# A change to a kernel

A Trainium2 kernel in Tile for eight cores. Each change is traced through the code before it is run; then its result is given, and at the end why.

## The inputs

From the reference program:

~~~python
kernel_name = 'mk_xattn_ffn_d2_seqx_r4_59702d'
~~~

The reference program's inputs, by name, type and shape, before any split over the cores:

~~~text
x: bfloat16 [16, 256, 256]
ctx_1024: bfloat16 [16, 77, 256]
L0_xattn_W_q: bfloat16 [256, 1024]
L0_xattn_W_k: bfloat16 [256, 64]
L0_xattn_W_v: bfloat16 [256, 64]
L0_xattn_W_o: bfloat16 [1024, 256]
L0_ffn_w1: bfloat16 [256, 1024]
L0_ffn_b1: bfloat16 [1024]
L0_ffn_w2: bfloat16 [1024, 256]
L0_ffn_b2: bfloat16 [256]
L1_xattn_w_q: bfloat16 [256, 256]
L1_xattn_w_kv: bfloat16 [256, 512]
L1_xattn_w_proj: bfloat16 [256, 256]
L1_xattn_w_rel: bfloat16 [1, 16]
L1_ffn_ln_gamma: bfloat16 [256]
L1_ffn_ln_beta: bfloat16 [256]
L1_ffn_mu: bfloat16 [256, 16, 16]
L1_ffn_scale: bfloat16 [1]
L1_ffn_w1: bfloat16 [16, 256, 64]
L1_ffn_b1: bfloat16 [16, 64]
L1_ffn_w2: bfloat16 [16, 64, 256]
L1_ffn_b2: bfloat16 [16, 256]
~~~

## The kernel

This version passes the check below. Lines that stand in the diff are not repeated here, as marked.

~~~python
import concourse.bass as bass
from concourse import mybir
F32 = mybir.dt.float32
BF = mybir.dt.bfloat16
ACT = mybir.ActivationFunctionType
ALU = mybir.AluOpType
AX = mybir.AxisListType
def input_shard_spec():
    ax = ("core_a", "core_b", "hbm")
    return {"x": (ax, None, None), "ctx_1024": (ax, None, None)}
def kernel(tc, ins, outs):
    nc = tc.nc
    V, S, G, T = nc.vector, nc.scalar, nc.gpsimd, nc.tensor
    out = outs[0]
    K = 77
    with (
        tc.sbuf_pool(name="w", bufs=1) as wp,
        tc.sbuf_pool(name="a", bufs=1) as ap_,
        tc.sbuf_pool(name="p", bufs=3) as pp,
        tc.sbuf_pool(name="s", bufs=4) as sp,
        tc.sbuf_pool(name="p1", bufs=8) as p1,
        tc.sbuf_pool(name="f", bufs=2) as fp,
        tc.psum_pool(name="sc", bufs=2) as ps_sc,
        tc.psum_pool(name="g", bufs=4) as ps_g,
    ):
        def W(shape, dt, name):
            return wp.tile(shape, dt, name=name)
        x_in = W([128, 2, 2, 256], BF, "x_in")
        ctx = W([128, 2, 256], BF, "ctx")
        wk = W([128, 2, 2, 64], BF, "wk")
        wv = W([128, 2, 64], BF, "wv")
        wq = W([128, 2, 1024], BF, "wq")
        wo = W([128, 8, 256], BF, "wo")
        f1 = W([128, 2, 1024], BF, "f1")
        f2 = W([128, 8, 256], BF, "f2")
        fb1 = W([128, 8], BF, "fb1")
        fb2 = W([128, 256], BF, "fb2")
        q1 = W([128, 2, 256], BF, "q1")
        kv1 = W([128, 2, 512], BF, "kv1")
        pj1 = W([128, 2, 256], BF, "pj1")
        wrel = W([128, 16], BF, "wrel")
        gam = W([128, 256], BF, "gam")
        bet = W([128, 256], BF, "bet")
        mu = W([128, 2, 256], BF, "mu")
# ... lines 45 to 51 stand in the diff
        nc.sync.dma_start(out=x_in[:, 1], in_=ins["x"][1].rearrange("(t p) d -> p t d", p=128))
        wk_src = ins["L0_xattn_W_k"].rearrange("(c p) d -> p c d", p=128)
        nc.scalar.dma_start(out=wk[:, :, 0, :], in_=wk_src)
        nc.scalar.dma_start(out=wk[:, :, 1, :], in_=wk_src)
        nc.sync.dma_start(out=wq[:], in_=ins["L0_xattn_W_q"].rearrange("(c p) d -> p c d", p=128))
        nc.sync.dma_start(out=wv[:], in_=ins["L0_xattn_W_v"].rearrange("(c p) d -> p c d", p=128))
        nc.sync.dma_start(out=wo[:], in_=ins["L0_xattn_W_o"].rearrange("(c p) d -> p c d", p=128))
        nc.sync.dma_start(out=f1[:], in_=ins["L0_ffn_w1"].rearrange("(c p) d -> p c d", p=128))
        nc.sync.dma_start(out=f2[:], in_=ins["L0_ffn_w2"].rearrange("(c p) d -> p c d", p=128))
        nc.sync.dma_start(out=fb1[:], in_=ins["L0_ffn_b1"].rearrange("(c p) -> p c", p=128))
        nc.sync.dma_start(out=fb2[:], in_=ins["L0_ffn_b2"][:].partition_broadcast(128))
        nc.sync.dma_start(out=kv1[:], in_=ins["L1_xattn_w_kv"].rearrange("(c p) d -> p c d", p=128))
        nc.sync.dma_start(out=q1[:], in_=ins["L1_xattn_w_q"].rearrange("(c p) d -> p c d", p=128))
        nc.sync.dma_start(out=wrel[:], in_=ins["L1_xattn_w_rel"][0].partition_broadcast(128))
        nc.sync.dma_start(out=pj1[:], in_=ins["L1_xattn_w_proj"].rearrange("(c p) d -> p c d", p=128))
        nc.sync.dma_start(out=mu[:], in_=ins["L1_ffn_mu"].rearrange("(c p) e s -> p c (e s)", p=128))
        nc.sync.dma_start(out=gam[:], in_=ins["L1_ffn_ln_gamma"][:].partition_broadcast(128))
        nc.sync.dma_start(out=bet[:], in_=ins["L1_ffn_ln_beta"][:].partition_broadcast(128))
        nc.sync.dma_start(out=scl[:], in_=ins["L1_ffn_scale"][:].partition_broadcast(128))
        for c in range(2):
            nc.sync.dma_start(
                out=m1[:, c].rearrange("p j e h -> p (j e) h"),
# ... lines 74 to 80 stand in the diff
                in_=ins["L1_ffn_b2"][c * 8:(c + 1) * 8, :].unsqueeze(1).to_broadcast([8, 16, 256]),
            )
        ident = W([128, 128], BF, "ident")
# ... lines 84 to 95 stand in the diff
        V.memset(ones[:], 1.0)
        negk = W([128, 1], F32, "negk")
        G.iota(negk[:], pattern=[[0, 1]], base=0, channel_multiplier=-1,
# ... lines 99 to 120 stand in the diff
            for c in range(2):
                T.transpose(pt[:, b * 2 + c, 0:K], ctx[0:K, b, c * 128:(c + 1) * 128], ident[0:K, 0:K])
        V.tensor_copy(ctxT[:].rearrange("p b c k -> p (b c) k"), pt[:, :, 0:K])
        pk = ps_g.tile([128, 2, 256], F32, name="g")
# ... lines 125 to 133 stand in the diff
                T.matmul(pv[0:K, b, 0:64], ctxT[:, b, c, :], wv[:, c, :], start=(c == 0), stop=(c == 1))
        V.tensor_copy(v1[0:K, :, 0:64], pv[0:K, :, 0:64])
        def ctx_l1():
            ekw = chk[:, 128:144]
            V.memset(ekw, 1.0)
            S.activation(out=chk[:, 144:145], in_=sclf[:], func=ACT.Exp)
            S.activation(out=ekw[0:K], in_=wrel[0:K], func=ACT.Exp, scale=negk[0:K])
            V.tensor_copy(vr[0:K, :, :, 16], ekw[0:K].unsqueeze(1).to_broadcast([K, 2, 16]))
            kT1 = W([128, 2, 2, K], BF, "kT1")
            for c in range(2):
                pk1 = ps_g.tile([128, 2, 256], F32, name="g")
                for cc in range(2):
                    T.matmul(pk1[:, :, 0:K], kv1[:, cc, c * 128:(c + 1) * 128], ctxT[:, :, cc, :],
                             start=(cc == 0), stop=(cc == 1))
# ... lines 148 to 155 stand in the diff
                    T.matmul(pv1[0:K, b, :], ctxT[:, b, c, :], kv1[:, c, 256:512], start=(c == 0), stop=(c == 1))
            V.tensor_copy(vrs[0:K, :, :, 0:16], pv1[0:K].rearrange("p b (h d) -> p b h d", h=16))
# ... lines 158 to 164 stand in the diff
            pn = ps_g.tile([128, 2], F32, name="g")
            for m in range(2):
                for c in range(2):
# ... lines 168 to 185 stand in the diff
                for c in range(2):
                    T.transpose(pt[:, c, t * 128:(t + 1) * 128], src[:, t, c * 128:(c + 1) * 128], ident[:])
            V.tensor_copy(dstT[:], pt[:])
        def layernormT(x, b):
            mv, rs = stats(x)
            xn = sp.tile([128, 2, 256], BF, name="xn")
# ... lines 192 to 199 stand in the diff
            V.reduce_max(out=mx[:], in_=sc[:], axis=AX.X)
            V.tensor_tensor(out=sc[:], in0=sc[:], in1=mx[:].unsqueeze(2).to_broadcast([128, 4, K]), op=ALU.subtract)
            S.activation(out=sc[:], in_=sc[:], func=ACT.Exp)
            sm = fp.tile([128, 4], F32, name="ssm")
            V.reduce_sum(out=sm[:], in_=sc[:], axis=AX.X)
            V.reciprocal(sm[:], sm[:])
            pn = fp.tile([128, 4, K], BF, name="spn")
            V.tensor_tensor(out=pn[:], in0=sc[:], in1=sm[:].unsqueeze(2).to_broadcast([128, 4, K]), op=ALU.mult)
            ptt = ps_g.tile([128, 4, 128], BF, name="g")
            for h in range(4):
                T.transpose(ptt[0:K, h], pn[:, h], ident[:])
            V.tensor_copy(P[0:K, :, t * 128:(t + 1) * 128], ptt[0:K])
        flip = [0]
        def evac(dst, src):
            flip[0] ^= 1
            if flip[0]:
                V.tensor_copy(dst, src)
# ... lines 217 to 223 stand in the diff
                for m in range(4):
                    for c in range(2):
                        T.matmul(pq[:, m], wq[:, c, (g * 4 + m) * 128:(g * 4 + m + 1) * 128], xnT[:, c],
# ... lines 227 to 260 stand in the diff
                    else:
                        o = b * 32 + (qd * 2 + j) * 4
                        rd = chk[:, o:o + 4].rearrange("p (t h) -> p t h", t=2)
                    V.reciprocal(rd, po[:, :, :, 64])
                    on = pp.tile([128, 2, 2, 64], BF, name="on")
                    V.tensor_tensor(out=on[:], in0=po[:, :, :, 0:64],
                                    in1=rd.unsqueeze(3).to_broadcast([128, 2, 2, 64]), op=ALU.mult)
                    for t in range(2):
# ... lines 269 to 283 stand in the diff
            for g in range(2):
                ph = ps_sc.tile([128, 4, 256], F32, name="sc")
                for m in range(4):
                    for c in range(2):
                        T.matmul(ph[:, m], f1[:, c, (g * 4 + m) * 128:(g * 4 + m + 1) * 128], xnT[:, c],
# ... lines 289 to 333 stand in the diff
                else:
                    o = 64 + b * 32 + t * 16
                    rd = chk[:, o:o + 16]
# ... lines 337 to 458 stand in the diff
        V.tensor_copy(fb1f[:], fb1[:])
        sclf = W([128, 1], F32, "sclf")
        V.tensor_copy(sclf[:], scl[:])
        every = [W([128, 8, 512], BF, f"every{b}") for b in range(2)]
        evf = W([128, 8, 2], BF, "evf")
        ov = out.rearrange("(r b) (t p) d -> b p r t d", b=2, p=128)
        def verdict():
            cl = W([128, 145], F32, "chkc")
            V.tensor_scalar(out=cl[:], in0=chk[:], scalar1=1e-12, scalar2=1e12, op0=ALU.max, op1=ALU.min)
            V.tensor_tensor(out=cl[:], in0=cl[:], in1=chk[:], op=ALU.is_equal)
            cnt = W([128, 1], BF, "chkn")
            with nc.allow_low_precision("counts up to 145 are exact in bf16"):
                V.reduce_sum(out=cnt[:], in_=cl[:], axis=AX.X)
            pc = ps_g.tile([128, 1], F32, name="g")
            T.matmul(pc[:], ones[:], cnt[:], start=True, stop=True)
            mine = W([128, 2], BF, "mine")
            V.tensor_scalar(out=mine[:], in0=pc[:].to_broadcast([128, 2]), scalar1=128 * 145 - 0.5, scalar2=None,
                            op0=ALU.is_lt)
            return mine
        def send(cc, b, y):
            cc.remote_dma_broadcast_einops(every[b][:], y[:].rearrange("p t d -> p (t d)"),
                                           remote_sem=cc.sems[b], repeat="R p f -> S p R f")
            cc.wait_inc(cc.sems[b], 16, acquire=[every[b][:]])
        def store(b):
# ... lines 483 to 500 stand in the diff
        V.tensor_copy(badi[:], bad[:])
        for b in range(2):
            store(b)
        flag = nc.values_load(badi[0:1, 0:1], min_val=0, max_val=1)
        with tc.If(flag > 0):
# ... lines 506 to 517 stand in the diff
~~~

## The check

Each version is built for the chip and then run in the instruction-level simulator with its race detector on. The run must end, and the outputs must be finite and agree with the reference within bounds. A version can fail by a data race, a semaphore race, a deadlock, NaN or inf, wrong values, a read of memory that it has not written, or a refusal by the build. The simulator fills memory that was never written with NaN and refuses most reads of bytes that still belong to an earlier tile. Tile gives a tile its slot at its first write; tiles of one tag take their slots in the order in which the code first writes them, while other ready work may be reordered; a deadlock over slots is found when the kernel is built.

## Change 1, to the kernel above

~~~diff
--- before.py
+++ after.py
@@ -45,7 +45,7 @@
         scl = W([128, 1], BF, "scl")
         m1 = W([128, 2, 8, 2, 64], BF, "m1")
         m2 = W([128, 8, 256], BF, "m2")
-        mb1 = W([128, 8], BF, "mb1")
+        mb1 = W([8, 128], BF, "mb1")
         mb2 = W([128, 2, 256], BF, "mb2")
         nc.sync.dma_start(out=x_in[:, 0], in_=ins["x"][0].rearrange("(t p) d -> p t d", p=128))
         nc.scalar.dma_start(out=ctx[0:K], in_=ins["ctx_1024"].rearrange("b k d -> k b d"))
@@ -74,7 +74,7 @@
                 in_=ins["L1_ffn_w1"][:, c * 128:(c + 1) * 128, :].rearrange("e p h -> p e h"),
             )
         nc.sync.dma_start(out=m2[:], in_=ins["L1_ffn_w2"].rearrange("(j e) h d -> (e h) j d", e=2))
-        nc.sync.dma_start(out=mb1[:], in_=ins["L1_ffn_b1"].rearrange("(j e) h -> (e h) j", e=2))
+        nc.sync.dma_start(out=mb1[:], in_=ins["L1_ffn_b1"].rearrange("(j e) h -> j (e h)", e=2))
         for c in range(2):
             nc.sync.dma_start(
                 out=mb2[:, c, :],
@@ -84,12 +84,18 @@
         G.memset(ident[:], 1.0)
         G.affine_select(out=ident[:], in_=ident[:], pattern=[[1, 128]], compare_op=ALU.is_equal,
                         fill=0.0, base=0, channel_multiplier=-1)
-        hm = W([128, 8], BF, "hm")
-        G.memset(hm[:], 1.0)
-        G.affine_select(out=hm[:], in_=hm[:], pattern=[[-16, 8]], compare_op=ALU.is_ge,
+        hm = W([128, 4], BF, "hm")
+        hm8 = W([128, 2, 4], BF, "hm8")
+        G.memset(hm8[:], 1.0)
+        G.affine_select(out=hm8[:], in_=hm8[:], pattern=[[-64, 2], [-16, 4]], compare_op=ALU.is_ge,
                         fill=0.0, base=0, channel_multiplier=1)
-        G.affine_select(out=hm[:], in_=hm[:], pattern=[[16, 8]], compare_op=ALU.is_ge,
+        G.affine_select(out=hm8[:], in_=hm8[:], pattern=[[64, 2], [16, 4]], compare_op=ALU.is_ge,
                         fill=0.0, base=15, channel_multiplier=-1)
+        G.tensor_tensor(out=hm[:], in0=hm8[:, 0], in1=hm8[:, 1], op=ALU.add)
+        bsel = W([8, 8, 32], BF, "bsel")
+        G.memset(bsel[:], 1.0)
+        G.affine_select(out=bsel[:], in_=bsel[:], pattern=[[1, 8], [0, 32]], compare_op=ALU.is_equal,
+                        fill=0.0, base=0, channel_multiplier=-1)
         nhalf = W([128, 2], F32, "nhalf")
         V.memset(nhalf[:], -0.5)
         ones = W([128, 128], BF, "ones")
@@ -99,22 +105,25 @@
                allow_small_or_imprecise_dtypes=True)
         warm = W([128, 1], F32, "warm")
         S.activation(out=warm[:], in_=nhalf[:, 0:1], func=ACT.Exp)
+        kD = W([128, 2, K], BF, "kD")
         kEO = W([128, 2, 2, K], BF, "kEO")
-        V.memset(kEO[:], 0.0)
+        G.memset(kEO[:], 0.0)
         v1 = W([128, 2, 65], BF, "v1")
         V.memset(v1[:, :, 64:65], 1.0)
-        kbd = W([128, 2, 2, 8, K], BF, "kbd")
+        kbd = W([128, 2, 2, 4, K], BF, "kbd")
         vr = W([128, 2, 16, 17], BF, "vr")
         vrs = W([128, 2, 16, 17], BF, "vrs")
         V.memset(vrs[:, :, :, 16:17], 1.0)
         chk = W([128, 145], F32, "chk")
         relk = W([128, 16, K], F32, "relk")
+        kbz = W([128, 2, 2, 2, 4, K], BF, "kbz")
+        G.memset(kbz[:], 0.0)
         hbd = [W([128, 8, 32], BF, f"hbd{b}") for b in range(2)]
         for b in range(2):
             G.memset(hbd[b][:], 0.0)
-        so1 = [W([128, 2, 257], BF, f"so{b}") for b in range(2)]
+        xm = [W([128, 2, 257], BF, f"xm{b}") for b in range(2)]
         for b in range(2):
-            V.memset(so1[b][:, :, 256:257], 1.0)
+            V.memset(xm[b][:, :, 256:257], 1.0)
         ctxT = W([128, 2, 2, K], BF, "ctxT")
         pt = ps_g.tile([128, 4, 128], BF, name="g")
         for b in range(2):
@@ -125,9 +134,10 @@
         for c in range(2):
             T.matmul(pk[:, :, 0:K], wk[:, c].rearrange("p a d -> p (a d)"), ctxT[:, :, c, :],
                      start=(c == 0), stop=(c == 1))
+        V.tensor_scalar(out=kD[:], in0=pk[:, :, 0:K], scalar1=0.125, scalar2=None, op0=ALU.mult)
         for par in range(2):
             r = slice(par * 64, par * 64 + 64)
-            V.tensor_scalar(out=kEO[r, :, par, :], in0=pk[r, :, 0:K], scalar1=0.125, scalar2=None, op0=ALU.mult)
+            G.tensor_copy(kEO[r, :, par, :], kD[r])
         pv = ps_g.tile([128, 2, 256], F32, name="g")
         for b in range(2):
             for c in range(2):
@@ -148,8 +158,8 @@
                 V.tensor_scalar(out=kT1[:, :, c, :], in0=pk1[:, :, 0:K], scalar1=0.25, scalar2=None, op0=ALU.mult)
             for b in range(2):
                 for c in range(2):
-                    G.tensor_tensor(out=kbd[:, b, c], in0=kT1[:, b, c].unsqueeze(1).to_broadcast([128, 8, K]),
-                                    in1=hm[:].unsqueeze(2).to_broadcast([128, 8, K]), op=ALU.mult)
+                    G.tensor_tensor(out=kbd[:, b, c], in0=kT1[:, b, c].unsqueeze(1).to_broadcast([128, 4, K]),
+                                    in1=hm[:].unsqueeze(2).to_broadcast([128, 4, K]), op=ALU.mult)
             pv1 = ps_g.tile([128, 2, 256], F32, name="g")
             for b in range(2):
                 for c in range(2):
@@ -158,7 +168,7 @@
             for b in range(2):
                 V.tensor_tensor(out=vr[0:K, b, :, 0:16], in0=pv1[0:K, b].rearrange("p (h d) -> p h d", h=16),
                                 in1=ekw[0:K].unsqueeze(2).to_broadcast([K, 16, 16]), op=ALU.mult)
-        muv = W([128, 2], F32, "muv")
+        mun = W([128, 2, 256], BF, "mun")
         def mu_norm():
             mu2 = W([128, 2, 256], BF, "mu2")
             G.tensor_tensor(out=mu2[:], in0=mu[:], in1=mu[:], op=ALU.mult)
@@ -168,18 +178,27 @@
                     T.matmul(pn[:, m:m + 1], mu2[:, c, m * 128:(m + 1) * 128], ones[:, 0:1], start=(c == 0), stop=(c == 1))
             n2 = W([128, 2], F32, "mun2")
             V.tensor_scalar(out=n2[:], in0=pn[:], scalar1=1e-24, scalar2=None, op0=ALU.max)
+            muv = W([128, 2], F32, "muv")
             G.tensor_tensor(out=muv[:], in0=n2[:], in1=nhalf[:], op=ALU.pow)
+            dg = W([128, 2, 128], F32, "dg")
+            for m in range(2):
+                G.tensor_scalar(out=dg[:, m], in0=identf[:], scalar1=muv[:, m:m + 1], scalar2=sclf[:],
+                                op0=ALU.mult, op1=ALU.mult)
+            pb = ps_g.tile([128, 256], F32, name="g")
+            T.matmul(pb[:], onesf[:], dg[:].rearrange("p m s -> p (m s)"), start=True, stop=True)
+            for c in range(2):
+                V.tensor_tensor(out=mun[:, c], in0=pb[:], in1=mu[:, c], op=ALU.mult)
+        def rsq(src):
+            rs = sp.tile([128, 2], F32, name="rs")
+            G.scalar_tensor_tensor(out=rs[:], in0=src, scalar=1e-5, in1=nhalf[:], op0=ALU.add, op1=ALU.pow)
+            return rs
         def stats(x):
             st = sp.tile([128, 2, 6], F32, name="st")
             mv = sp.tile([128, 2, 2], F32, name="mv")
             for t in range(2):
                 V.bn_stats(st[:, t], x[:, t])
                 V.bn_aggr(mv[:, t], st[:, t])
-            ve = sp.tile([128, 2], F32, name="ve")
-            V.tensor_scalar(out=ve[:], in0=mv[:, :, 1], scalar1=1e-5, scalar2=None, op0=ALU.add)
-            rs = sp.tile([128, 2], F32, name="rs")
-            G.tensor_tensor(out=rs[:], in0=ve[:], in1=nhalf[:], op=ALU.pow)
-            return mv, rs
+            return mv, rsq(mv[:, :, 1])
         def transpose_to(src, dstT):
             pt = ps_g.tile([128, 2, 256], BF, name="g")
             for t in range(2):
@@ -192,8 +211,10 @@
             for t in range(2):
                 V.tensor_scalar(out=xn[:, t], in0=x[:, t], scalar1=mv[:, t, 0:1], scalar2=rs[:, t:t + 1],
                                 op0=ALU.subtract, op1=ALU.mult)
+            yield
             xnT = ap_.tile([128, 2, 256], BF, name=f"xnT{b}")
             transpose_to(xn, xnT)
+            yield
             return xnT
         def true_softmax(sc, P, t):
             mx = fp.tile([128, 4], F32, name="smx")
@@ -217,7 +238,7 @@
             else:
                 S.copy(dst, src)
         def attn0(b, x, safe=False):
-            xnT = layernormT(x, b)
+            xnT = yield from layernormT(x, b)
             qT = ap_.tile([128, 8, 256], BF, name=f"qT{b}")
             for g in range(2):
                 pq = ps_sc.tile([128, 4, 256], F32, name="sc")
@@ -227,34 +248,39 @@
                                  start=(c == 0), stop=(c == 1))
                 for m in range(0, 4, 2):
                     evac(qT[:, g * 4 + m:g * 4 + m + 2], pq[:, m:m + 2])
+                yield
             oT = ap_.tile([128, 8, 256], BF, name=f"oT{b}")
-            for qd in range(4):
+            def probs(qd):
                 P = pp.tile([128, 4, 256], BF, name="P")
                 if safe:
                     for t in range(2):
-                        pst = ps_g.tile([128, 4, K], F32, name="g")
+                        pst = ps_g.tile([128, 2, 2, K], F32, name="g")
                         for j in range(2):
-                            T.matmul(pst[:, 2 * j:2 * j + 2], qT[:, qd * 2 + j, t * 128:(t + 1) * 128], kEO[:, b],
+                            T.matmul(pst[:, :, j], qT[:, qd * 2 + j, t * 128:(t + 1) * 128], kEO[:, b],
                                      start=True, stop=True)
                         sc = fp.tile([128, 4, K], F32, name="ssc")
-                        V.tensor_copy(sc[:], pst[:])
+                        V.tensor_copy(sc[:], pst[:].rearrange("p a j k -> p (a j) k"))
                         if t == 0:
                             G.affine_select(out=sc[:], in_=sc[:], pattern=[[0, 4], [-1, K]], compare_op=ALU.is_ge,
                                             fill=-1e9, base=0, channel_multiplier=1)
                         true_softmax(sc, P, t)
-                else:
-                    ps = ps_sc.tile([128, 4, 256], F32, name="sc")
-                    for h in range(4):
-                        T.matmul(ps[0:K, h], kEO[:, b, h % 2, :], qT[:, qd * 2 + h // 2], start=True, stop=True)
-                    S.activation(out=P[0:K], in_=ps[0:K], func=ACT.Exp)
-                    G.affine_select(out=P[0:K, :, 0:K], in_=P[0:K, :, 0:K], pattern=[[0, 4], [1, K]],
-                                    compare_op=ALU.is_ge, fill=0.0, base=0, channel_multiplier=-1)
+                    return P
+                ps = ps_sc.tile([128, 4, 256], F32, name="sc")
+                for j in range(2):
+                    for par in range(2):
+                        r = slice(par * 64, par * 64 + 64)
+                        T.matmul(ps[0:K, par * 2 + j], kD[r, b], qT[r, qd * 2 + j], start=True, stop=True)
+                S.activation(out=P[0:K], in_=ps[0:K], func=ACT.Exp)
+                G.affine_select(out=P[0:K, :, 0:K], in_=P[0:K, :, 0:K], pattern=[[0, 4], [1, K]],
+                                compare_op=ALU.is_ge, fill=0.0, base=0, channel_multiplier=-1)
+                return P
+            def weigh(qd, P):
                 pt = ps_g.tile([128, 2, 256], BF, name="g")
                 for j in range(2):
                     po = ps_g.tile([128, 2, 2, 65], F32, name="g")
                     for t in range(2):
                         for h in range(2):
-                            T.matmul(po[:, t, h], P[0:K, 2 * j + h, t * 128:(t + 1) * 128], v1[0:K, b],
+                            T.matmul(po[:, t, h], P[0:K, 2 * h + j, t * 128:(t + 1) * 128], v1[0:K, b],
                                      start=True, stop=True)
                     if safe:
                         rd = sp.tile([128, 2, 2], F32, name="rd")[:]
@@ -269,15 +295,23 @@
                         T.transpose(pt[:, j, t * 128:(t + 1) * 128],
                                     on[:, t].rearrange("p h d -> p (h d)"), ident[:])
                 evac(oT[:, qd * 2:qd * 2 + 2], pt[:])
-            acc = ps_g.tile([128, 2, 256], F32, name="g")
-            for t in range(2):
+            Pq = probs(0)
+            yield
+            for qd in range(4):
+                nxt = probs(qd + 1) if qd < 3 else None
+                weigh(qd, Pq)
+                Pq = nxt
+                yield
+            x1 = ap_.tile([128, 2, 256], F32, name=f"x1{b}")
+            for t in range(2):
+                acc = ps_g.tile([128, 256], F32, name="g")
                 for c in range(8):
-                    T.matmul(acc[:, t], oT[:, c, t * 128:(t + 1) * 128], wo[:, c], start=(c == 0), stop=(c == 7))
-            x1 = ap_.tile([128, 2, 256], F32, name=f"x1{b}")
-            V.tensor_tensor(out=x1[:], in0=acc[:], in1=x[:], op=ALU.add)
+                    T.matmul(acc[:], oT[:, c, t * 128:(t + 1) * 128], wo[:, c], start=(c == 0), stop=(c == 7))
+                V.tensor_tensor(out=x1[:, t], in0=acc[:], in1=x[:, t], op=ALU.add)
+            yield
             return x1
         def ffn0(b, x):
-            xnT = layernormT(x, b)
+            xnT = yield from layernormT(x, b)
             xb = ap_.tile([128, 2, 256], F32, name=f"xb{b}")
             G.tensor_tensor(out=xb[:], in0=x[:], in1=fb2[:].unsqueeze(1).to_broadcast([128, 2, 256]), op=ALU.add)
             hT = ap_.tile([128, 8, 256], BF, name=f"hT{b}")
@@ -289,45 +323,57 @@
                                  start=(c == 0), stop=(c == 1))
                 for m in range(4):
                     S.activation(out=hT[:, g * 4 + m], in_=ph[:, m], func=ACT.Gelu, bias=fb1f[:, g * 4 + m:g * 4 + m + 1])
-            acc = ps_g.tile([128, 2, 256], F32, name="g")
-            for t in range(2):
+                yield
+            x2 = ap_.tile([128, 2, 256], F32, name=f"x2{b}")
+            for t in range(2):
+                acc = ps_g.tile([128, 256], F32, name="g")
                 for c in range(8):
-                    T.matmul(acc[:, t], hT[:, c, t * 128:(t + 1) * 128], f2[:, c], start=(c == 0), stop=(c == 7))
-            x2 = ap_.tile([128, 2, 256], F32, name=f"x2{b}")
-            V.tensor_tensor(out=x2[:], in0=acc[:], in1=xb[:], op=ALU.add)
+                    T.matmul(acc[:], hT[:, c, t * 128:(t + 1) * 128], f2[:, c], start=(c == 0), stop=(c == 7))
+                V.tensor_tensor(out=x2[:, t], in0=acc[:], in1=xb[:, t], op=ALU.add)
+            yield
             return x2
         def attn1(b, x, safe=False):
-            xnT = layernormT(x, b)
+            xnT = yield from layernormT(x, b)
             qT = ap_.tile([128, 2, 256], BF, name=f"qT1{b}")
             pq = ps_g.tile([128, 2, 256], F32, name="g")
             for m in range(2):
                 for c in range(2):
                     T.matmul(pq[:, m], q1[:, c, m * 128:(m + 1) * 128], xnT[:, c], start=(c == 0), stop=(c == 1))
             evac(qT[:], pq[:])
+            yield
             Ps = []
-            for qd in range(4):
-                P = p1.tile([128, 4, 256], BF, name="P1")
-                Ps.append(P)
-                if safe:
-                    h0 = (qd % 2) * 4
-                    for t in range(2):
-                        pst = ps_g.tile([128, 4, K], F32, name="g")
-                        T.matmul(pst[:], qT[:, qd // 2, t * 128:(t + 1) * 128], kbd[:, b, qd // 2, h0:h0 + 4],
-                                 start=True, stop=True)
-                        sc = fp.tile([128, 4, K], F32, name="ssc")
-                        V.tensor_tensor(out=sc[:], in0=pst[:], in1=relk[:, qd * 4:qd * 4 + 4], op=ALU.add)
-                        true_softmax(sc, P, t)
-                    continue
-                ps = ps_sc.tile([128, 4, 256], F32, name="sc")
-                for h in range(4):
-                    hh = qd * 4 + h
-                    T.matmul(ps[0:K, h], kbd[:, b, hh // 8, hh % 8, :], qT[:, hh // 8], start=True, stop=True)
-                S.activation(out=P[0:K], in_=ps[0:K], func=ACT.Exp)
+            for c in range(2):
+                for pr in range(2):
+                    P = p1.tile([128, 4, 256], BF, name="P1")
+                    Ps.append(P)
+                    if safe:
+                        for t in range(2):
+                            pst = ps_g.tile([128, 2, 2, K], F32, name="g")
+                            for hf in range(2):
+                                r = slice(hf * 64, hf * 64 + 64)
+                                T.matmul(pst[:, hf], qT[:, c, t * 128:(t + 1) * 128], kbz[:, b, c, hf, pr * 2:pr * 2 + 2],
+                                         start=True, stop=True)
+                            sc = fp.tile([128, 4, K], F32, name="ssc")
+                            for hf in range(2):
+                                h0 = c * 8 + hf * 4 + pr * 2
+                                V.tensor_tensor(out=sc[:, hf * 2:hf * 2 + 2], in0=pst[:, hf], in1=relk[:, h0:h0 + 2],
+                                                op=ALU.add)
+                            true_softmax(sc, P, t)
+                    else:
+                        ps = ps_sc.tile([128, 4, 256], F32, name="sc")
+                        for i in range(2):
+                            for hf in range(2):
+                                r = slice(hf * 64, hf * 64 + 64)
+                                T.matmul(ps[0:K, hf * 2 + i], kbd[r, b, c, pr * 2 + i], qT[r, c], start=True, stop=True)
+                        S.activation(out=P[0:K], in_=ps[0:K], func=ACT.Exp)
+                    yield
             on = pp.tile([128, 2, 256], BF, name="on1")
+            oT = ap_.tile([128, 2, 256], BF, name=f"oT1{b}")
             for t in range(2):
                 po = ps_g.tile([128, 16, 17], F32, name="g")
                 for hh in range(16):
-                    T.matmul(po[:, hh], Ps[hh // 4][0:K, hh % 4, t * 128:(t + 1) * 128],
+                    c, hf, pr, i = hh // 8, hh // 4 % 2, hh // 2 % 2, hh % 2
+                    T.matmul(po[:, hh], Ps[c * 2 + pr][0:K, hf * 2 + i, t * 128:(t + 1) * 128],
                              (vrs if safe else vr)[0:K, b, hh], start=True, stop=True)
                 if safe:
                     rd = sp.tile([128, 16], F32, name="rd1")[:]
@@ -337,122 +383,122 @@
                 V.reciprocal(rd, po[:, :, 16])
                 V.tensor_tensor(out=on[:, t].rearrange("p (h d) -> p h d", h=16), in0=po[:, :, 0:16],
                                 in1=rd.unsqueeze(2).to_broadcast([128, 16, 16]), op=ALU.mult)
-            oT = ap_.tile([128, 2, 256], BF, name=f"oT1{b}")
+                yield
             transpose_to(on, oT)
-            acc = ps_g.tile([128, 2, 256], F32, name="g")
-            for t in range(2):
-                for c in range(2):
-                    T.matmul(acc[:, t], oT[:, c, t * 128:(t + 1) * 128], pj1[:, c], start=(c == 0), stop=(c == 1))
             x3 = ap_.tile([128, 2, 256], F32, name=f"x3{b}")
-            V.tensor_tensor(out=x3[:], in0=acc[:], in1=x[:], op=ALU.add)
+            for t in range(2):
+                acc = ps_g.tile([128, 256], F32, name="g")
+                for c in range(2):
+                    T.matmul(acc[:], oT[:, c, t * 128:(t + 1) * 128], pj1[:, c], start=(c == 0), stop=(c == 1))
+                V.tensor_tensor(out=x3[:, t], in0=acc[:], in1=x[:, t], op=ALU.add)
+            yield
             return x3
         def moe(b, x, safe=False):
             mv, rs = stats(x)
+            u = sp.tile([128, 2, 256], F32, name="u")
+            for t in range(2):
+                V.scalar_tensor_tensor(out=u[:, t], in0=x[:, t], scalar=mv[:, t, 0:1], in1=gam[:],
+                                       op0=ALU.subtract, op1=ALU.mult)
             t1 = sp.tile([128, 2], F32, name="t1")
-            V.tensor_tensor(out=t1[:], in0=rs[:], in1=rs[:], op=ALU.mult)
-            V.tensor_tensor(out=t1[:], in0=t1[:], in1=mv[:, :, 1], op=ALU.mult)
-            V.tensor_scalar(out=t1[:], in0=t1[:], scalar1=1e-5, scalar2=None, op0=ALU.add)
-            r2 = sp.tile([128, 2], F32, name="r2")
-            G.tensor_tensor(out=r2[:], in0=t1[:], in1=nhalf[:], op=ALU.pow)
-            V.tensor_tensor(out=r2[:], in0=r2[:], in1=rs[:], op=ALU.mult)
-            y = sp.tile([128, 2, 256], F32, name="y")
-            for t in range(2):
-                V.tensor_scalar(out=y[:, t], in0=x[:, t], scalar1=mv[:, t, 0:1], scalar2=r2[:, t:t + 1],
-                                op0=ALU.subtract, op1=ALU.mult)
-            V.tensor_tensor(out=y[:], in0=y[:], in1=gam[:].unsqueeze(1).to_broadcast([128, 2, 256]), op=ALU.mult)
-            xn = sp.tile([128, 2, 256], BF, name="xnm")
-            V.tensor_tensor(out=xn[:], in0=y[:], in1=bet[:].unsqueeze(1).to_broadcast([128, 2, 256]), op=ALU.add)
+            G.tensor_tensor(out=t1[:], in0=rs[:], in1=rs[:], op=ALU.mult)
+            G.tensor_tensor(out=t1[:], in0=t1[:], in1=mv[:, :, 1], op=ALU.mult)
+            r2 = rsq(t1[:])
+            r12 = sp.tile([128, 2], F32, name="r12")
+            G.tensor_tensor(out=r12[:], in0=r2[:], in1=rs[:], op=ALU.mult)
+            xn = xm[b]
+            for t in range(2):
+                V.scalar_tensor_tensor(out=xn[:, t, 0:256], in0=u[:, t], scalar=r12[:, t:t + 1], in1=bet[:],
+                                       op0=ALU.mult, op1=ALU.add)
+            yield
+            xnT = ap_.tile([128, 2, 256], BF, name=f"xuT{b}")
+            transpose_to(xn, xnT)
             n2 = sp.tile([128, 2], F32, name="n2")
             sq = sp.tile([128, 256], BF, name="sq")
             for t in range(2):
-                S.activation(out=sq[:], in_=xn[:, t], func=ACT.Square, accum_out=n2[:, t:t + 1])
-            V.tensor_scalar(out=n2[:], in0=n2[:], scalar1=1e-24, scalar2=None, op0=ALU.max)
+                S.activation(out=sq[:], in_=xn[:, t, 0:256], func=ACT.Square, accum_out=n2[:, t:t + 1])
             iv = sp.tile([128, 2], F32, name="iv")
-            G.tensor_tensor(out=iv[:], in0=n2[:], in1=nhalf[:], op=ALU.pow)
-            xu = sp.tile([128, 2, 256], BF, name="xu")
-            for t in range(2):
-                V.tensor_scalar(out=xu[:, t], in0=xn[:, t], scalar1=iv[:, t:t + 1], scalar2=sclf[:],
-                                op0=ALU.mult, op1=ALU.mult)
-            xuT = ap_.tile([128, 2, 256], BF, name=f"xuT{b}")
-            transpose_to(xu, xuT)
+            G.scalar_tensor_tensor(out=iv[:], in0=n2[:], scalar=1e-24, in1=nhalf[:], op0=ALU.max, op1=ALU.pow)
+            yield
             pl = ps_g.tile([128, 2, 256], F32, name="g")
-            for m in range(2):
-                for c in range(2):
-                    T.matmul(pl[:, m], mu[:, c, m * 128:(m + 1) * 128], xuT[:, c], start=(c == 0), stop=(c == 1))
+            for t in range(2):
+                for c in range(2):
+                    T.matmul(pl[:, t], xnT[:, c, t * 128:(t + 1) * 128], mun[:, c], start=(c == 0), stop=(c == 1))
+            E = ap_.tile([128, 2, 256], BF, name=f"E{b}")
             ET = ap_.tile([128, 2, 256], BF, name=f"ET{b}")
-            ds = sp.tile([128, 2], F32, name="ds")
-            Ex = ET
+            cs = sp.tile([128, 2], F32, name="cs")
             if safe:
                 lg = fp.tile([128, 2, 256], F32, name="slg")
                 nm = fp.tile([128, 2], F32, name="snm")
-                Ex = fp.tile([128, 2, 256], BF, name="sEx")
-                for m in range(2):
-                    V.tensor_scalar(out=lg[:, m], in0=pl[:, m], scalar1=muv[:, m:m + 1], scalar2=None, op0=ALU.mult)
+                Ec = fp.tile([128, 2, 256], BF, name="sEc")
+                for t in range(2):
+                    V.tensor_scalar(out=lg[:, t], in0=pl[:, t], scalar1=iv[:, t:t + 1], scalar2=None, op0=ALU.mult)
                 V.tensor_reduce(out=nm[:], in_=lg[:], axis=AX.X, op=ALU.max, negate=True)
-                for m in range(2):
-                    S.activation(out=Ex[:, m], in_=lg[:, m], func=ACT.Exp, bias=nm[:, m:m + 1], accum_out=ds[:, m:m + 1])
+                for t in range(2):
+                    S.activation(out=Ec[:, t], in_=lg[:, t], func=ACT.Exp, bias=nm[:, t:t + 1], accum_out=cs[:, t:t + 1])
+                transpose_to(Ec, ET)
                 ptk = ps_g.tile([128, 2, 256], F32, name="g")
                 for m in range(2):
                     for t in range(2):
-                        T.transpose(ptk[:, t, m * 128:(m + 1) * 128], lg[:, m, t * 128:(t + 1) * 128], identf[:])
+                        T.transpose(ptk[:, m, t * 128:(t + 1) * 128], lg[:, t, m * 128:(m + 1) * 128], identf[:])
                 nt = fp.tile([128, 2], F32, name="snt")
                 V.tensor_reduce(out=nt[:], in_=ptk[:], axis=AX.X, op=ALU.max, negate=True)
-                Et = fp.tile([128, 2, 256], F32, name="sEt")
-                st_ = fp.tile([128, 2], F32, name="sst")
+                Et = fp.tile([128, 2, 256], BF, name="sEt")
+                for m in range(2):
+                    S.activation(out=Et[:, m], in_=ptk[:, m], func=ACT.Exp, bias=nt[:, m:m + 1])
+                transpose_to(Et, E)
+            else:
                 for t in range(2):
-                    S.activation(out=Et[:, t], in_=ptk[:, t], func=ACT.Exp, bias=nt[:, t:t + 1], accum_out=st_[:, t:t + 1])
-                V.reciprocal(st_[:], st_[:])
-                En = fp.tile([128, 2, 256], BF, name="sEn")
+                    S.activation(out=E[:, t], in_=pl[:, t], func=ACT.Exp, scale=iv[:, t:t + 1], accum_out=cs[:, t:t + 1])
+            yield
+            rc = sp.tile([128, 2], F32, name="rc")
+            V.reciprocal(rc[:], cs[:])
+            si = sp.tile([128, 2, 256], BF, name="si")
+            for m in range(2):
+                psi = ps_g.tile([128, 257], F32, name="g")
                 for t in range(2):
-                    V.tensor_scalar(out=En[:, t], in0=Et[:, t], scalar1=st_[:, t:t + 1], scalar2=None, op0=ALU.mult)
-                transpose_to(En, ET)
-            else:
-                for m in range(2):
-                    S.activation(out=ET[:, m], in_=pl[:, m], func=ACT.Exp, scale=muv[:, m:m + 1],
-                                 accum_out=ds[:, m:m + 1])
-            V.reciprocal(ds[:], ds[:])
-            DT = sp.tile([128, 2, 256], BF, name="DT")
-            for m in range(2):
-                V.tensor_scalar(out=DT[:, m], in0=Ex[:, m], scalar1=ds[:, m:m + 1], scalar2=None, op0=ALU.mult)
-            D = sp.tile([128, 2, 256], BF, name="D")
-            transpose_to(DT, D)
-            psi = ps_g.tile([128, 2, 256], F32, name="g")
-            for c in range(2):
-                for t in range(2):
-                    T.matmul(psi[:, c], xn[:, t, c * 128:(c + 1) * 128], D[:, t], start=(t == 0), stop=(t == 1))
+                    T.matmul(psi[:], E[:, t, m * 128:(m + 1) * 128], xn[:, t], start=(t == 0), stop=(t == 1))
+                ds = sp.tile([128, 1], F32, name="ds")
+                V.reciprocal(ds[:], psi[:, 256:257])
+                V.tensor_scalar(out=si[:, m], in0=psi[:, 0:256], scalar1=ds[:], scalar2=None, op0=ALU.mult)
+            yield
             siT = ap_.tile([128, 2, 256], BF, name=f"siT{b}")
-            evac(siT[:], psi[:])
-            ph = ps_g.tile([128, 2, 256], F32, name="g")
-            phv = ph[:, 0].rearrange("p (j s) -> p j s", j=8)
+            transpose_to(si, siT)
+            yield
+            ph = ps_g.tile([128, 8, 32], F32, name="g")
+            T.matmul(ph[:], mb1[:], bsel[:], start=True, stop=False)
             for j in range(8):
                 for c in range(2):
-                    T.matmul(phv[:, j], m1[:, c, j].rearrange("p e h -> p (e h)"), siT[:, c, j * 32:(j + 1) * 32],
-                             start=(c == 0), stop=(c == 1))
-            hp = sp.tile([128, 8, 32], F32, name="hp")
-            V.tensor_tensor(out=hp[:], in0=phv, in1=mb1[:].unsqueeze(2).to_broadcast([128, 8, 32]), op=ALU.add)
+                    T.matmul(ph[:, j], m1[:, c, j].rearrange("p e h -> p (e h)"), siT[:, c, j * 32:(j + 1) * 32],
+                             start=False, stop=(c == 1))
             for e in range(2):
                 r = slice(e * 64, e * 64 + 64)
                 c = slice(e * 16, e * 16 + 16)
-                S.activation(out=hbd[b][r, :, c], in_=hp[r, :, c], func=ACT.Gelu)
-            pso = ps_g.tile([128, 2, 256], F32, name="g")
-            for j in range(8):
-                T.matmul(pso[(j % 4) * 32:(j % 4) * 32 + 32, j // 4], hbd[b][:, j], m2[:, j], start=True, stop=True,
-                         tile_position=(0, (j % 4) * 32))
-            V.tensor_tensor(out=so1[b][:, :, 0:256], in0=pso[:], in1=mb2[:], op=ALU.add)
+                S.activation(out=hbd[b][r, :, c], in_=ph[r, :, c], func=ACT.Gelu)
+            if not safe:
+                transpose_to(E, ET)
+            yield
+            so = ap_.tile([128, 2, 256], BF, name=f"so{b}")
+            for c in range(2):
+                pso = ps_g.tile([128, 256], F32, name="g")
+                for j in range(4):
+                    T.matmul(pso[j * 32:j * 32 + 32], hbd[b][:, c * 4 + j], m2[:, c * 4 + j], start=True, stop=True,
+                             tile_position=(0, j * 32))
+                V.tensor_tensor(out=so[:, c], in0=pso[:], in1=mb2[:, c], op=ALU.add)
+            yield
             y_out = ap_.tile([128, 2, 256], BF, name=f"yo{b}")
             for t in range(2):
-                pc = ps_g.tile([128, 257], F32, name="g")
-                for c in range(2):
-                    T.matmul(pc[:], ET[:, c, t * 128:(t + 1) * 128], so1[b][:, c], start=(c == 0), stop=(c == 1))
-                rc = sp.tile([128, 1], F32, name="rc")
-                V.reciprocal(rc[:], pc[:, 256:257])
-                V.scalar_tensor_tensor(out=y_out[:, t], in0=pc[:, 0:256], scalar=rc[:], in1=x[:, t],
+                pc = ps_g.tile([128, 256], F32, name="g")
+                for c in range(2):
+                    T.matmul(pc[:], ET[:, c, t * 128:(t + 1) * 128], so[:, c], start=(c == 0), stop=(c == 1))
+                V.scalar_tensor_tensor(out=y_out[:, t], in0=pc[:], scalar=rc[:, t:t + 1], in1=x[:, t],
                                        op0=ALU.mult, op1=ALU.add)
             return y_out
         kio = W([128, K], F32, "kio")
         G.iota(kio[:], pattern=[[1, K]], base=0, channel_multiplier=0, allow_small_or_imprecise_dtypes=True)
         wrelf = W([128, 16], F32, "wrelf")
         G.tensor_copy(wrelf[:], wrel[:])
+        onesf = W([128, 128], F32, "onesf")
+        G.memset(onesf[:], 1.0)
         identf = W([128, 128], F32, "identf")
         G.tensor_copy(identf[:], ident[:])
         fb1f = W([128, 8], F32, "fb1f")
@@ -483,18 +529,31 @@
             for r in range(0, 8, 4):
                 for t in range(2):
                     nc.sync.dma_start(out=ov[b][:, r:r + 4, t], in_=every[b][:, r:r + 4, t * 256:(t + 1) * 256])
-        xs = [x_in[:, b] for b in range(2)]
-        xs = [attn0(b, xs[b]) for b in range(2)]
-        ctx_l1()
-        mu_norm()
-        xs = [ffn0(b, xs[b]) for b in range(2)]
-        xs = [attn1(b, xs[b]) for b in range(2)]
-        mine = verdict()
+        ys, mine = [None, None], []
+        def chain(b, safe=False):
+            x = x_in[:, b]
+            x = yield from attn0(b, x, safe)
+            if not safe and b == 0:
+                ctx_l1()
+            x = yield from ffn0(b, x)
+            if not safe and b == 0:
+                mu_norm()
+            x = yield from attn1(b, x, safe)
+            if not safe and b == 1:
+                mine.append(verdict())
+            ys[b] = yield from moe(b, x, safe)
+        def weave(*gens):
+            live = list(gens)
+            while live:
+                for g in list(live):
+                    if next(g, live) is live:
+                        live.remove(g)
+        weave(chain(0), chain(1))
         with tc.collective(replica_groups=[list(range(8))], shared_outs=[evf[:]] + [e[:] for e in every], sems=3) as cc:
-            cc.remote_dma_broadcast_einops(evf[:], mine[:], remote_sem=cc.sems[2], repeat="R p f -> S p R f")
+            cc.remote_dma_broadcast_einops(evf[:], mine[0][:], remote_sem=cc.sems[2], repeat="R p f -> S p R f")
             cc.wait_inc(cc.sems[2], 16, acquire=[evf[:]])
             for b in range(2):
-                send(cc, b, moe(b, xs[b]))
+                send(cc, b, ys[b])
         bad = W([1, 1], F32, "bad")
         V.reduce_max(out=bad[:], in_=evf[0:1, :, 0], axis=AX.X)
         badi = W([1, 1], mybir.dt.int32, "badi")
@@ -506,12 +565,14 @@
             for h in range(16):
                 G.tensor_scalar(out=relk[:, h], in0=kio[:], scalar1=wrelf[:, h:h + 1], scalar2=-1.0,
                                 op0=ALU.mult, op1=ALU.mult)
-            xs = [x_in[:, b] for b in range(2)]
-            xs = [attn0(b, xs[b], True) for b in range(2)]
-            xs = [ffn0(b, xs[b]) for b in range(2)]
-            xs = [attn1(b, xs[b], True) for b in range(2)]
+            for b in range(2):
+                for c in range(2):
+                    for hf in range(2):
+                        r = slice(hf * 64, hf * 64 + 64)
+                        G.tensor_copy(kbz[r, b, c, hf], kbd[r, b, c])
+            weave(chain(0, True), chain(1, True))
             with tc.collective(replica_groups=[list(range(8))], shared_outs=[e[:] for e in every], sems=2) as cc:
                 for b in range(2):
-                    send(cc, b, moe(b, xs[b], True))
+                    send(cc, b, ys[b])
             for b in range(2):
                 store(b)
~~~

### Trace

1. The diff, in its order.
 - `mb1` becomes [8,128], loaded as `"(j e) h -> j (e h)"`.
 - `hm` shrinks to [128,4], built from `hm8`; `bsel` [8,8,32] is new.
 - `kD` and `kbz` are new, `kbd` has 4 heads, `kEO` is filled by G; `so1` goes and `xm` [128,2,257] arrives.
 - `mu_norm` makes `mun` through `dg`, `pb`; `rsq` replaces the `ve` pair.
 - `layernormT`, `attn0`, `ffn0`, `attn1`, `moe` become generators; `probs`/`weigh` split the softmax; score matmuls use 64-row operands.
 - `moe` keeps tokens on partitions: `E`, `cs`, `rc`, `si`, bias by matmul, `so`.
 - `onesf` is new; `chain` and `weave` replace the list loops; `moe` moves before the collective; the If block fills `kbz`.

2. Masks. `hm8` keeps p-64a-16i >= 0 and 15-p+64a+16i >= 0, so p lies in block 4a+i. Adding a=0 and a=1 gives hm[p,i]=1 when (p//16)%4==i: p=0 gives i=0, p=70 gives i=0, p=127 gives i=3. `bsel` keeps j-p==0, so row p is one on its 32 columns. Both are SBUF work on G, written before use.

3. Layer 0 scores. `wk` holds W_k twice, so `pk` rows 0-63 and 64-127 both hold k^T, and `kD` is that times 0.125. Do two row tiles meet in one bank? The Trainium skill's PSUM page says different row tiles must not access one bank at the same time, and Tile does not guard this. `ps` is [128,4,256] F32, 4096 bytes, two banks; the output is `ps[0:K, par * 2 + j]`. par=0 writes indices 0,1, bank 0; par=1 writes 2,3, bank 1. Each row tile owns a bank. The next use of the slot follows the S read of `ps`, a tracked dependency.

4. Head order. qT chunk m holds head 2m on rows 0-63 and 2m+1 above. P index is 2*par+j, and `weigh` reads `P[0:K, 2 * h + j, ...]` with h=par. For qd=0, j=1, h=0 it reads index 1, written by par=0, j=1: head 2. `on[:, t]` is ordered (h d) for chunk j, matching `oT`. The safe path writes `pst[:, :, j]` from `kEO[:, b]`, order (par j) too; 4*77*4=1232 bytes fit one bank.

5. Layer 1. `ps[0:K, hf * 2 + i]` puts hf 0 in bank 0 and hf 1 in bank 1: one row tile each again. kbd[r,b,c,pr*2+i] masks head c*8+hf*4+pr*2+i. The decode for hh=0 is (0,0,0,0), for hh=6 (0,1,1,0), index 2 of Ps[1], for hh=15 (1,1,1,1), index 3 of Ps[3]. Written and read agree. Safe: `kbz` is zero except `[r, b, c, hf]`, copied in the If before `weave`; `relk` starts at c*8+hf*4+pr*2. These match as well.

6. Weave order. Is anything used before its code is emitted? Each round steps chain 0 before chain 1, with equal yields per stage. `ctx_l1()` follows attn0(0) and precedes any attn1, so `kbd`, `vr` exist. `mu_norm()` follows ffn0(0) and precedes any moe. `verdict()` follows attn1(1); attn1(0) has finished by then, so chk 0-127 and `ctx_l1`'s 128-144 are written. `sclf`, `identf`, `onesf` stand above the weave. `next(g, live) is live` ends each generator once.

7. Slots over yields. Tag P, 3 bufs: chain 0 takes P1, chain 1 P2, chain 0 then P3 with `probs(1)`, and `weigh(0)` ends P1. Chain 1's `probs(1)` takes that slot; its weigh ends P2, which serves chain 0's `probs(2)`. Peak is three, and every awaited reader stands earlier. P1 needs 2*4=8 of 8. Tag g, 4 bufs: po, pt, po in `weigh`; none is left unread at a yield. In `sp`, `iv`, `cs`, `rc`, `xn`, `si` live over yields, two each, of 4. No cycle forms. In `ap_`, `xnT{b}` is rewritten only after the earlier stage's matmuls in code order; `ET` gets its slot at `transpose_to`.

8. `mu_norm`. n2[p,m] is the squared norm of column m*128+p. `dg` is a diagonal of muv*scl; ones times it spreads that value over all partitions, column m*128+s. `mun[:, c] = pb*mu[:, c]`. The fp32 operands match in dtype; 256 columns fit a bank; G touches only SBUF.

9. `moe` algebra. u*r12+bet equals the former normalisation. Logits are (xn·mun)*iv, the same product. `cs` sums over slots per token, the combine denominator; `psi` column 256, from the ones column of `xm`, sums E over tokens per slot, the dispatch denominator. `psi[128,257]` is 1028 bytes. In safe mode Ec is shifted by the token maximum and Et by the slot maximum; the transposes land as ET[slot, m, token] and E[token, t, slot], as the consumers index them.

10. Bias accumulation. Can `start=True, stop=False` over all of `ph` hurt the later groups? The first matmul has 8 rows, 128 output partitions and 256 columns, and sets the bits for all columns. The 16 later ones use `start=False`, so each adds; no second start clears the bank. It yields mb1[j,(e h)] on block j. The 8-row matmul starts at row 0 as the 128-row ones do, and the tensor page states that matmuls start and complete in program order. `hbd` then reads both halves, with zeros elsewhere.

11. Output and operands. `pso[j * 32:...]` uses column tiles of one bank, which the PSUM page permits on disjoint partitions. `so[:, c]` plus `mb2[:, c]` fits c*4+j. `G.scalar_tensor_tensor` reads SBUF F32 only, with `pow` already run on G; the Trainium skill does not list this form for G, and nothing printed refuses it.

12. Collective. `ys[b]` exists before the send; `mine[0]` replaces `mine`; sems and waits stay at 16. The If pass rewrites `ys` and uses the second collective as before.

13. No fault survives the trace. The riskiest access is the pair of row tiles writing one `ps` tile; `par * 2 + j` and `hf * 2 + i` close it by separate banks. Some doubt remains over the G operand form and the accumulated bias. The forecast is a pass.

Verdict before the run: it passes the check (chance of passing: 82 in 100).

### Result

The version was refused by the build.

~~~text
ValueError: I-249: Engine Pool is invalid for TensorScalarPtr instruction. Must be DVE. A scalar_tensor_tensor runs only on the Vector engine (DVE), and the compiler refuses the program. Use nc.vector.scalar_tensor_tensor
~~~

## Trying a fix

Step 11 of the trace names the form, `G.scalar_tensor_tensor`, and lets it pass because `pow` already runs on G. I-249 refuses the instruction itself, TensorScalarPtr on Pool, whatever its ALU operations. The cut is two Pool instructions per site, `rsq` and `iv` alike.

~~~diff
--- before.py
+++ after.py
@@ -191,5 +191,7 @@
         def rsq(src):
             rs = sp.tile([128, 2], F32, name="rs")
-            G.scalar_tensor_tensor(out=rs[:], in0=src, scalar=1e-5, in1=nhalf[:], op0=ALU.add, op1=ALU.pow)
+            ve = sp.tile([128, 2], F32, name="ve")
+            V.tensor_scalar(out=ve[:], in0=src, scalar1=1e-5, scalar2=None, op0=ALU.add)
+            G.tensor_tensor(out=rs[:], in0=ve[:], in1=nhalf[:], op=ALU.pow)
             return rs
         def stats(x):
@@ -418,5 +420,6 @@
                 S.activation(out=sq[:], in_=xn[:, t, 0:256], func=ACT.Square, accum_out=n2[:, t:t + 1])
             iv = sp.tile([128, 2], F32, name="iv")
-            G.scalar_tensor_tensor(out=iv[:], in0=n2[:], scalar=1e-24, in1=nhalf[:], op0=ALU.max, op1=ALU.pow)
+            V.tensor_scalar(out=n2[:], in0=n2[:], scalar1=1e-24, scalar2=None, op0=ALU.max)
+            G.tensor_tensor(out=iv[:], in0=n2[:], in1=nhalf[:], op=ALU.pow)
             yield
             pl = ps_g.tile([128, 2, 256], F32, name="g")
~~~

Both refused instructions become a `V.tensor_scalar` followed by `G.tensor_tensor` with `pow`, forms that the passing kernel already built. The values stay the same. Tag `ve` adds 32 bytes per partition in each of four slots, and no `ve` tile lives over a yield. The remaining risk is a fault that the refusal hid: the bias matmul, the row tiles, the woven slots or the If pass. None is visible, so a pass is likely. Chance of passing: 77 in 100.

The patched version stopped with an error in the simulator.

~~~text
concourse.bass_interp.WorkerFailure: Worker process crashed during simulation: 1 (exit code 1), 2 (exit code 1), 5 (exit code 1), 6 (exit code 1), 8 (exit code 1)
Worker 1 raised RuntimeError: I-1168: start=False matmul into g_1164 outside an open accumulation group in that PSUM bank (none started, already stopped, or the data belongs to another group): missing start=True?
(The other workers' errors are in this exception's `raised`, and on stderr.)
~~~

### A second try, on top of the first

The first refusal is gone: the version now builds, and the simulator shows a fault that I-249 hid. I-1168 rejects a `start=False` matmul into `g_1164`, a tile of tag g, outside an open group. It is likely `ph`, since among the printed matmuls only there does `start=False` follow a stop. `T.matmul(ph[:], mb1[:], bsel[:], start=True, stop=False)` opens one group. Block j=0 adds twice, and its c=1 matmul carries `stop=True`. Block j=1 then arrives with `start=False` and no group open. Step 10 of the trace checked the written-bits but not the stop. A repair has to give each of the eight stops its own start. One group per block, its bias matmul last, does so.

~~~diff
--- before.py
+++ after.py
@@ -469,9 +469,9 @@
             yield
             ph = ps_g.tile([128, 8, 32], F32, name="g")
-            T.matmul(ph[:], mb1[:], bsel[:], start=True, stop=False)
             for j in range(8):
                 for c in range(2):
                     T.matmul(ph[:, j], m1[:, c, j].rearrange("p e h -> p (e h)"), siT[:, c, j * 32:(j + 1) * 32],
-                             start=False, stop=(c == 1))
+                             start=(c == 0), stop=False)
+                T.matmul(ph[:, j], mb1[:], bsel[:, j], start=False, stop=True)
             for e in range(2):
                 r = slice(e * 64, e * 64 + 64)
~~~

Each block now opens with `start=(c == 0)`, adds c=1, then adds `mb1[j]` through `bsel[:, j]` and stops. The next start clears bits, not data, and block j is complete by then, as in the kernel before the change. Eight bias matmuls of 32 columns replace one of 256. The risks are an 8-row matmul adding into a bank that 128-row ones write, and later code not yet reached: the column tiles, the sends, the If pass. Chance of passing: 77 in 100.

The patched version passed the check.

The pass confirms both cures together, but no run tested the per-block groups apart from the `V.tensor_scalar` split, and the patched version was not run on a chip. The first cause's "two Pool instructions per site" is false: each site gets one on V, one on G. "A repair has to" is too strong: no printed run rules out one late stop, and none shows that such a stop would cover only block 7's columns. Fusion and the single 256-column bias matmul are given up. That `g_1164` was a `ph` tile is borne out: only the matmuls into `ph` differ between the run that raised I-1168 and the run that passed.

## Why change 1 failed

Two rules decide. The first comes from the build's message: the Vector engine alone runs a scalar_tensor_tensor, whatever its operations. Before the change `V.tensor_scalar` took the add or the max and `G.tensor_tensor` took `pow`, both legal. The patched version keeps `G.tensor_scalar` with the pointer scalars `muv` and `sclf` in `mu_norm` and passes, so the refusal does not extend to that form.

The second comes from the simulator's message: in this kernel a `start=False` matmul needs an open accumulation group in its PSUM bank. The bias matmul opened one group for all of `ph`, and `stop=(c == 1)` ended it at block 0, so the next block had no group to join. Before the change each block had its own start and stop, and the bias was added by V after the matmuls.

The Trainium skill's PSUM page says that the stop flag has no observable effect on hardware and that the written-bits alone choose between adding and overwriting. By that page the sums would have come out right, so the second objection is the checker's. The patched grouping satisfies it by giving each block a whole group. This second patch therefore only quiets the check; the first, which moves the add and the max to V, cures the refusal by the build.

On a chip. The build refuses this version, so no program exists and nothing reaches a chip.

The trace in hindsight. Step 11 reached the right line and closed it wrongly with "nothing printed refuses it". The absence of a rule was taken as permission. It also carried `pow` over from `G.tensor_tensor`, although a legal ALU operation on one instruction says nothing about which instructions the engine accepts. Step 13 then counted the form as mild doubt.

The printed code held a warning. On the diff's removed lines the old kernel wrote the fused form on V, `V.scalar_tensor_tensor(out=y_out[:, t], ...)`, and spent two instructions where `pow` ran on G. The diff turned those pairs, all but the one in `mu_norm`, into single calls of a kind that no printed old line issues on G. That shows an untried pair of engine and instruction; the refusal itself needs the engine rule. Step 1 passed over it, saying only that `rsq` "replaces the `ve` pair".

Step 10 asked the right question about `ph` and answered it from the written-bits alone. It followed every start and no stop, so it missed that the group was closed after block 0, which the simulator refuses. Step 13 named the accumulated bias as a doubt without saying what could fail.

The bank split of steps 3 and 5 and the slot count of step 7 hold, and the patched version keeps those lines.

To carry over. When a change fuses two instructions into one on GpSimd, check that the fused instruction itself is allowed there, apart from its ALU operations and operands; by this message `scalar_tensor_tensor` belongs to the Vector engine alone. When a change merges accumulation groups, follow each stop as well as each start: the simulator can refuse a `start=False` matmul after the group's stop.
